# A change to a kernel

A Trainium2 kernel in raw Bass. Each change is traced through the code before it is run; then its result is given, and at the end why.

## The inputs

The reference program's inputs, by name, type and shape:

~~~text
x: float32 [3327, 256]
adj: int32 [3327, 3327]
L0_gnn_W: float32 [256, 256]
L0_gnn_r: float32 [512, 1]
L0_ffn_gate_w: float32 [256, 8]
L0_ffn_gate_b: float32 [8]
L0_ffn_W1: float32 [8, 256, 512]
L0_ffn_b1: float32 [8, 512]
L0_ffn_W2: float32 [8, 512, 256]
L0_ffn_b2: float32 [8, 256]
L1_gnn_weight: float32 [256, 256]
L1_gnn_weight_u: float32 [4, 64, 1]
L1_gnn_weight_v: float32 [4, 64, 1]
L1_gnn_bias: float32 [1, 256]
L1_gnn_proj_w: float32 [256, 256]
L1_gnn_proj_b: float32 [256]
L1_ffn_Wr: float32 [256, 8]
L1_ffn_br: float32 [8]
L1_ffn_ln_g: float32 [8, 256]
L1_ffn_ln_b: float32 [8, 256]
L1_ffn_W1: float32 [8, 256, 1024]
L1_ffn_b1: float32 [8, 1024]
L1_ffn_W2: float32 [8, 1024, 256]
L1_ffn_b2: float32 [8, 256]
~~~

## The kernel

This version passes the check below. Parts that the changes do not touch are left out, as marked.

~~~python
from contextlib import ExitStack
import concourse.bass as bass
from concourse import mybir
ALU = mybir.AluOpType
ACT = mybir.ActivationFunctionType
F32 = mybir.dt.float32
BF16 = mybir.dt.bfloat16
U8 = mybir.dt.uint8
I8 = mybir.dt.int8
U32 = mybir.dt.uint32
F8 = mybir.dt.float8e4
I32 = mybir.dt.int32
AXX = mybir.AxisListType.X
P = 128
NODES = 3327
T = 26
# ... lines 17 to 22 left out
SLOPE = 0.2
PAIRS = T // 2
# ... lines 25 to 27 left out
MASK_WORDS = NP * T // 4
V_AT = MASK_AT + MASK_WORDS
# ... lines 30 to 35 stand in the diff
    def __init__(self, heads, bins, width):
        self.H = heads
        self.HD = D // heads
        self.B = bins
        self.W = width
        self.NQ = 3 if heads > 1 else 2
# ... lines 42 to 46 left out
def program(nc, x_in, adjT, w0T, w0, r0, w1, w1T, uv1, proj_wT, bias1, proj_b1,
            gate0, gate_b0, m0w1, m0b1, m0w2, m0b2, gate1, gate_b1, ln_g1, ln_b1, m1w1, m1b1, m1w2, m1b2,
            qd, xd, xs, out):
    ctx = ExitStack()
    with ctx:
        def sb(name, shape, dt=F32):
            return ctx.enter_context(nc.sbuf_tensor(name, shape, dt))
        def sem(name):
            held.append(nc.alloc_semaphore(name=name))
            return held[-1]
        held = []
        def hand_over():
            got, ones_ = list(held), list(start_at_one)
            held.clear()
            start_at_one.clear()
            return got, ones_
        bank = [ctx.enter_context(nc.psum_tensor(f"bank{i}", [P, 512], F32)) for i in range(8)]
        X = sb("X", [P, T * D])
        arena = sb("arena", [P, ARENA])
        def words(start, n):
            return arena[:, start:start + n]
        mask = words(MASK_AT, MASK_WORDS).bitcast(U8)
        V = words(V_AT, T * VW)
        ident = sb("ident", [P, P])
# ... lines 71 to 75 left out
        s_all = sb("s_all", [P, 2 * 4 * T])
        reach = sb("reach", [P, 8])
        reach_all = sb("reach_all", [P, 8])
# ... lines 79 to 81 left out
        edges = sb("edges", [P, 128])
        found = sb("found", [P, 4 * T])
        m_row = sb("m_row", [P, 4 * T])
        q_cols = sb("q_cols", [P, 3 * 4 * T])
        d_all = sb("d_all", [P, 4 * T])
        neg_sj = sb("neg_sj", [P, 4 * T])
        far = sb("far", [P, 1])
        is_far = sb("is_far", [P, 1], I32)
        ones = sb("ones", [P, P], BF16)
        earlier = sb("earlier", [P, P], BF16)
# ... lines 92 to 103 left out
        x_loaded = sem("x_loaded")
        const_ready = sem("const_ready")
        mask_loaded = [sem("mask_loaded0"), sem("mask_loaded1")]
        def loads_sync(sp):
            for g in range(2):
                sp.dma_start(X[:, g * PAIRS * D:(g + 1) * PAIRS * D].rearrange("p (t d) -> p t d", d=D),
                             x_in[g * PAIRS * P:(g + 1) * PAIRS * P, :].rearrange("(t p) d -> p t d", p=P)
                             ).then_inc(x_loaded, 16)
# ... lines 112 to 114 left out
        def constants_gpsimd(pool):
            pool.memset(ident[:, :], 0.0).then_inc(id_zero, 1)
            pool.wait_ge(id_zero, 1)
            pool.affine_select(out=ident[:, :], in_=ident[:, :], compare_op=ALU.not_equal, fill=1.0, base=0,
# ... lines 119 to 134 left out
            pool.iota(row_id[:, :], [[P, T]], base=1, channel_multiplier=1,
                      allow_small_or_imprecise_dtypes=True).then_inc(const_ready, 1)
# ... lines 137 to 145 stand in the diff
                    pool.dma_start(mask[:, at(c * NP, NP)].rearrange("p (a n) -> p a n", a=2),
                                   adjT[at(c * P, P), :].rearrange("p (a n) -> p a n", a=2)
                                   ).then_inc(mask_loaded[slot], 16)
            load(0, 0)
            load(1, 1)
            with pool.Fori(0, PAIRS // 2 - 1) as g:
                for slot in range(2):
                    pool.wait_ge(mask_loaded[slot], 32 * g + 32)
                    load(2 * g + 2 + slot, slot)
            pool.wait_ge(mask_loaded[0], 32 * 6)
            load(PAIRS - 1, 0)
        class Attention:
            def __init__(self, L, tag):
                self.L, self.tag = L, tag
                H, B = L.H, L.B
# ... lines 161 to 178 left out
                self.above = words(k, T * H * B // 2).bitcast(BF16)
                k += T * H * B // 2
# ... lines 181 to 186 stand in the diff
                RW = L.NQ * H * L.W
                self.rows = [words(k + r * RW, RW) for r in range(2)]
# ... lines 189 to 204 left out
                self.w_loaded = sem(tag + "w_loaded")
# ... lines 206 to 209 left out
                self.rstd_ready = sem(tag + "rstd_ready")
                self.wvec_ready = sem(tag + "wvec_ready")
# ... lines 212 to 222 stand in the diff
                self.m_steps = sem(tag + "m_steps")
                self.exps = sem(tag + "exps")
# ... lines 225 to 240 stand in the diff
                self.prob_used = [sem(f"{tag}prob_used{s}") for s in range(self.slots)]
                n_exp = len(self.exp_bank)
                self.exp_ready = [sem(f"{tag}exp_ready{k}") for k in range(n_exp)]
# ... lines 244 to 252 left out
                start_at_one.extend(self.tp_ready + self.vp_ready + self.xt_ready + self.vp_free + self.conv_used
                                    + self.rows_free + self.exp_used + self.prob_used + self.banks_free + [self.acc_free])
            def values_sync(self, sp):
                wc = self.w_cols
                mats = [(w0T, w0, r0), (w1, w1T, uv1)][self.L.H > 1]
                nw = self.L.H * self.L.HD
                sp.dma_start(self.wmat.rearrange("p (k n) -> p k n", n=wc)[:, :, 0:nw],
                             mats[0].rearrange("(k p) n -> p k n", p=P)).then_inc(self.w_loaded, 16)
                sp.dma_start(self.wT.rearrange("p (k n) -> p k n", n=D),
                             mats[1].rearrange("(k p) n -> p k n", p=P)).then_inc(self.w_loaded, 16)
                sp.dma_start(self.attn_vec.rearrange("p (k n) -> p k n", k=KC),
                             mats[2].rearrange("(k p) n -> p k n", p=P)).then_inc(self.w_loaded, 16)
                if self.L.H > 1:
                    sp.dma_start(self.proj.rearrange("p (k n) -> p k n", n=D),
                                 proj_wT.rearrange("(k p) n -> p k n", p=P)).then_inc(self.w_loaded, 16)
                    sp.dma_start(self.pbias[:, 0:D], bias1.partition_broadcast(P)).then_inc(self.w_loaded, 16)
                    sp.dma_start(self.pbias[:, D:2 * D], proj_b1.partition_broadcast(P)).then_inc(self.w_loaded, 16)
            def values_vector(self, v):
                L, H = self.L, self.L.H
# ... lines 272 to 277 left out
                if H > 1:
                    v.memset(V.rearrange("p (c n) -> p c n", n=65)[:, :, 64:65], 1.0)
                    v.tensor_tensor(self.pbias[:, 0:D], self.pbias[:, 0:D], self.pbias[:, D:2 * D],
                                    ALU.add).then_inc(self.pb, 1)
                    v.wait_ge(self.pb, 1)
# ... lines 283 to 285 left out
                def norm(i, s):
                    t = 2 * i + s
                    v.wait_ge(self.tp_ready[s], i + 1)
                    v.tensor_scalar(self.xn[s], X[:, at(t * D, D)], mv[:, at(t, 1)], rstd[:, at(t, 1)],
                                    ALU.subtract, ALU.mult).then_inc(self.xn_ready[s], 1)
                def keep(i, s):
                    t = 2 * i + s
                    vb = bank[2 + s]
                    v.wait_ge(self.vp_ready[s], i + 1 + 1)
                    if H > 1:
                        v.tensor_copy(V[:, at(t * VW, VW)].rearrange("p (h n) -> p h n", n=65)[:, :, 0:64],
                                      vb[:, 0:D].rearrange("p (h n) -> p h n", n=64))
                        v.tensor_tensor(X[:, at(t * D, D)], X[:, at(t * D, D)], self.pbias[:, 0:D],
                                        ALU.add).then_inc(self.pb, 1)
                        v.wait_ge(self.pb, t + 2)
# ... lines 301 to 303 left out
                    v.tensor_copy(s_cols[:, at(t, 1), :], vb[:, D:D + 2 * H].rearrange("p (o q) -> p o q", o=1)
                                  ).then_inc(self.vp_free[s], 1)
# ... lines 306 to 313 left out
            def values_scalar(self, a):
                layer_norm_sqrt(a, self)
                with a.Fori(0, PAIRS) as i:
                    for s in range(2):
                        a.wait_ge(self.tp_ready[s], i + 1 + 1)
                        a.wait_ge(self.vp_ready[s], i + 1)
                        a.copy(self.xt[s], bank[s][:, 0:D]).then_inc(self.xt_ready[s], 1)
            def values_tensor(self, pe):
                L, H = self.L, self.L.H
                pe.wait_ge(const_ready, CONSTS)
                pe.wait_ge(self.w_loaded, 48 if H == 1 else 96)
# ... lines 325 to 332 left out
                def turn(i, s):
                    pe.wait_ge(self.xn_ready[s], i + 1)
                    pe.wait_ge(self.xt_ready[s], i + 1)
                    for k in range(KC):
                        last = pe.transpose(bank[s][:, k * P:(k + 1) * P], self.xn[s][:, k * P:(k + 1) * P],
                                            ident[:, :])
                    last.then_inc(self.tp_ready[s], 1)
                def products(i, s):
                    pe.wait_ge(self.xt_ready[s], i + 1 + 1)
                    pe.wait_ge(self.vp_free[s], i + 1)
# ... lines 343 to 350 left out
                    last.then_inc(self.vp_ready[s], 1)
# ... lines 352 to 354 left out
                        turn(i + s, 1 - s)
                        products(i, s)
# ... lines 357 to 364 stand in the diff
                v.tensor_reduce(reach[:, 0:H], sj, AXX, ALU.max).then_inc(self.reach_part, 1)
                v.tensor_reduce(reach[:, H:2 * H], sj, AXX, ALU.min, negate=True).then_inc(self.reach_part, 1)
# ... lines 367 to 376 stand in the diff
                                ).then_inc(self.bin_steps, 1)
                v.wait_ge(self.bin_steps, 2)
                v.tensor_scalar(bin_w[:, 0:H], bin_w[:, 0:H], 1.0 / B, None, ALU.mult).then_inc(self.bin_steps, 1)
                v.wait_ge(self.bin_steps, 3)
                v.scalar_tensor_tensor(out=top_add[:, 0:H], in0=bin_w[:, 0:H], scalar=0.125, in1=s_min[:, 0:H],
                                       op0=ALU.mult, op1=ALU.add).then_inc(self.bin_steps, 1)
                v.wait_ge(const_ready, CONSTS)
                for h in range(H):
                    v.tensor_scalar(edges[:, h * B:(h + 1) * B], bin_no[:, 0:B], bin_w[:, h:h + 1], s_min[:, h:h + 1],
                                    ALU.mult, ALU.add).then_inc(self.edge_ready, 1)
                v.wait_ge(self.edge_ready, H)
                e3 = edges[:, 0:H * B].rearrange("p (h b) -> p h b", b=B)
                above = self.above.rearrange("p (t h b) -> p h t b", h=H, b=B)
                for h in range(H):
                    v.tensor_tensor(above[:, h, :, :],
# ... lines 392 to 397 stand in the diff
                pool.partition_all_reduce(reach_all[:, 0:2 * H], reach[:, 0:2 * H], P, bass.bass_isa.ReduceOp.max
                                          ).then_inc(self.reach_ready, 1)
# ... lines 400 to 405 left out
            def count_scalar(self, a):
                def body(pair, g, half):
                    a.wait_ge(mask_loaded[half], 32 * (g + 1))
                    for s in range(2):
                        a.wait_ge(self.conv_used[s], pair + 1)
                        a.copy(self.conv[s][:, 0:self.CA], mask[:, at((2 * pair + s) * NP, self.CA)]
                               ).then_inc(self.conv_a[s], 1)
                self.count_pairs(a, body)
            def count_vector(self, v):
                def body(pair, g, half):
                    v.wait_ge(mask_loaded[half], 32 * (g + 1))
                    for s in range(2):
                        v.wait_ge(self.conv_used[s], pair + 1)
                        v.tensor_copy(self.conv[s][:, self.CA:NP],
                                      mask[:, at((2 * pair + s) * NP + self.CA, NP - self.CA)]
                                      ).then_inc(self.conv_v[s], 1)
                self.count_pairs(v, body)
            def count_tensor(self, pe):
                H, B = self.L.H, self.L.B
                HB = H * B
                per = 512 // HB
                nb = -(-T // per)
                pe.wait_ge(self.edge_ready, H)
                for b in range(nb):
                    pe.matmul(bank[b][:, :], zeros[:, 0:P], zeros[:, :], start=True, stop=True)
                pe.wait_ge(self.above_ready, H)
                with pe.Fori(0, PAIRS) as pair:
                    for s in range(2):
                        pe.wait_ge(self.conv_a[s], pair + 1)
                        pe.wait_ge(self.conv_v[s], pair + 1)
                        for t in range(T):
                            last = pe.matmul(bank[t // per][:, t % per * HB:(t % per + 1) * HB],
                                             self.conv[s][:, t * P:(t + 1) * P],
                                             self.above[:, at((2 * pair + s) * HB, HB)],
                                             start=False, stop=False, skip_group_check=True)
                        last.then_inc(self.conv_used[s], 1)
            def rows_vector(self, v):
                L, H, B = self.L, self.L.H, self.L.B
                HB, HT = H * B, H * T
                per = 512 // HB
                nb = -(-T // per)
                for s in range(2):
                    v.wait_ge(self.conv_used[s], PAIRS + 1)
                for b in range(nb):
                    n = min(per, T - b * per) * HB
                    v.tensor_scalar(self.cpos[:, b * per * HB:b * per * HB + n], bank[b][:, 0:n], 0.0, None, ALU.is_gt
                                    ).then_inc(self.cpos_done, 1)
                v.wait_ge(self.cpos_done, nb)
                f3 = found[:, 0:HT].rearrange("p (h t) -> p h t", t=T)
                for h in range(H):
                    v.tensor_reduce(f3[:, h, :], self.cpos.rearrange("p (t h b) -> p h t b", h=H, b=B)[:, h, :, :],
                                    AXX, ALU.add).then_inc(self.found_done, 1)
                v.wait_ge(self.found_done, H)
                for h in range(H):
                    v.tensor_scalar(m_row[:, h * T:(h + 1) * T], found[:, h * T:(h + 1) * T], bin_w[:, h:h + 1],
                                    top_add[:, h:h + 1], ALU.mult, ALU.add).then_inc(self.top_done, 1)
                v.wait_ge(self.top_done, H)
                si = s_all[:, HT:2 * HT]
                m = m_row[:, 0:HT]
                v.tensor_tensor(m, si, m, ALU.add).then_inc(self.m_steps, 1)
                v.wait_ge(self.m_steps, 1)
                v.scalar_tensor_tensor(out=found[:, 0:HT], in0=m, scalar=SLOPE, in1=m, op0=ALU.mult, op1=ALU.max
                                       ).then_inc(self.m_steps, 1)
                v.wait_ge(self.m_steps, 2)
# ... lines 470 to 498 stand in the diff
                    for r in range(2):
                        body(2 * bp + r, bp, r, self.nt)
                body(self.L.blocks, self.L.blocks // 2, 0, self.L.tail // P)
            def attend_sync(self, sp):
                L = self.L
                q_all = qd[0:L.NQ * L.H * T, :].rearrange("(r t) p -> r (t p)", t=T)
# ... lines 505 to 510 left out
            def attend_scalar(self, a):
                L, H = self.L, self.L.H
                def body(b, bp, r, nt):
                    a.wait_ge(self.rows_loaded[r], 16 * (bp + 1))
                    with a.Fori(0, PAIRS) as i:
                        for s in range(2):
                            for h in range(H):
                                a.wait_ge(self.exp_used[h], b * T + 2 * i + s + 1)
                                a.activation(self.exp_bank[h][:, 0:nt * P], self.rows[r][:, h * L.W:h * L.W + nt * P],
                                             ACT.Exp, bias=s_all[:, at(h * T + 2 * i + s, 1)]
                                             ).then_inc(self.exp_ready[h], 1)
                self.each_block(a, body)
            def attend_vector(self, v):
                L, H, W = self.L, self.L.H, self.L.W
                def body(b, bp, r, nt):
                    w = nt * P
                    rows = self.rows[r]
                    with v.Fori(0, PAIRS) as i:
                        for s in range(2):
                            c = 2 * i + s
                            v.wait_ge(self.prob_used[s], b * PAIRS + i + 1)
                            for h in range(H):
                                v.wait_ge(self.exp_ready[h], b * T + c + 1)
                                v.scalar_tensor_tensor(
                                    out=self.prob[s][:, h * W:h * W + w], in0=rows[:, (H + h) * W:(H + h) * W + w],
                                    scalar=d_all[:, at(h * T + c, 1)], in1=self.exp_bank[h][:, 0:w],
                                    op0=ALU.mult, op1=ALU.max).then_inc(self.exp_used[h], 1)
                                v.scalar_tensor_tensor(
# ... lines 539 to 541 left out
                                    op0=ALU.not_equal, op1=ALU.mult).then_inc(self.live_ready, 1)
# ... lines 543 to 560 left out
                    for n in range(nt):
                        t = b * self.nt + n
                        for h in range(H):
                            xh = X[:, at(t * D + h * 64, 64)]
                            last = v.scalar_tensor_tensor(out=xh, in0=bank[n][:, h * 65:h * 65 + 64],
# ... lines 566 to 571 left out
            def attend_tensor(self, pe):
                L, H, W = self.L, self.L.H, self.L.W
# ... lines 574 to 597 left out
            def single_scalar(self, a):
                def body(b, bp, r, nt):
                    a.wait_ge(self.rows_loaded[r], 16 * (bp + 1))
                    def chunk(c, q, i):
                        s, used = q % 2, b * PAIRS + 2 * i + q // 2
                        a.wait_ge(self.exp_used[s], used + 1)
                        a.activation(self.exp_bank[s][:, 0:nt * P], self.rows[r][:, 0:nt * P], ACT.Exp,
                                     bias=s_all[:, at(c, 1)]).then_inc(self.exp_ready[s], 1)
                    self.each_chunk(a, chunk)
                self.each_block(a, body)
            def single_vector(self, v):
                L, W, nt_ = self.L, self.L.W, self.nt
                def larger(b, r, nt, c, q, i):
                    w, s, used = nt * P, q % 2, b * PAIRS + 2 * i + q // 2
                    v.wait_ge(self.prob_used[q], b * (7 - q // 2) + i + 1)
                    v.wait_ge(self.exp_ready[s], used + 1)
                    v.scalar_tensor_tensor(out=self.prob[q][:, 0:w], in0=self.rows[r][:, W:W + w],
                                           scalar=d_all[:, at(c, 1)], in1=self.exp_bank[s][:, 0:w],
                                           op0=ALU.mult, op1=ALU.max).then_inc(self.exp_used[s], 1)
# ... lines 617 to 648 left out
                B = L.blocks
# ... lines 650 to 656 left out
            def single_tensor(self, pe):
                L = self.L
# ... lines 659 to 679 left out
            def gelu_vector(self, v):
                with v.Fori(0, PAIRS) as i:
                    v.wait_ge(self.out_ready, i + 1)
                    xs = X[:, at(i * 2 * D, 2 * D)]
                    v.tensor_tensor(xs, xs, self.attn_out[:, at(i * 2 * D, 2 * D)], ALU.add
# ... lines 685 to 692 left out
        class Signed:
# ... lines 694 to 701 left out
            def __init__(self, A, tag):
# ... lines 703 to 720 left out
                self.sums = words(k, self.NT * 2 * self.HC)
                k += self.NT * 2 * self.HC
# ... lines 723 to 728 stand in the diff
                self.parts_used = [sem(f"{tag}parts_used{s}") for s in range(2)]
                self.row_loaded = [sem(f"{tag}row_loaded{r}") for r in range(2)]
# ... lines 731 to 746 left out
            def row_sync(self, sp):
                H = self.H
                flat = qd.rearrange("r p -> (r p)")
                with sp.Fori(0, H) as h:
# ... lines 751 to 753 left out
                                     flat[at(((2 * H + h) * T) * P + (2 * j + r) * self.W, nt * P)]
                                     .partition_broadcast(P)).then_inc(self.row_loaded[r], 16)
# ... lines 756 to 763 stand in the diff
                        def step(c, chunks, slot, nth):
                            a.wait_ge(self.sign_used[slot], nth + 1)
                            a.sem_inc(self.waited["a"], 1)
                            for q in range(chunks):
                                last = a.activation(self.sign[slot].bitcast(I8)[:, q * W:q * W + nt * P],
                                                    self.row[r][:, 0:nt * P], ACT.Sign,
                                                    bias=s_all[:, at(h * T + c + q, 1)])
# ... lines 771 to 780 left out
            def scale(self, eng, who, h, slot, first, last, before):
                HC, steps = self.HC, self.scale_steps[who]
                f = self.scaled[who].rearrange("p (k c x) -> p k c x", k=2, c=2)
                with eng.Fori(first, last) as i:
# ... lines 785 to 788 left out
                    for kind, e in enumerate((self.exp_sj, d_all)):
                        last_ = eng.tensor_tensor(f[:, kind, :, :], vals,
                                                  e[:, at(h * T + 2 * i, 2)].rearrange("p (c o) -> p c o", o=1)
                                                  .to_broadcast([P, 2, HC]), ALU.mult)
                    last_.then_inc(steps, 1)
                    eng.wait_ge(steps, done + 1)
                    for g in range(2):
# ... lines 796 to 800 left out
                        eng.tensor_tensor(sub_out, f, out_[:, :, :, g, :], ALU.subtract).then_inc(steps, 1)
                        eng.wait_ge(steps, done + 2 * g + 3)
            def scale_gpsimd(self, pool):
                n = PAIRS - self.FIRST
                for h in range(self.H):
                    if h == 0:
                        pool.wait_ge(self.exp_ready, 2)
# ... lines 808 to 810 left out
                    self.scale(pool, 0, h, h % 2, self.FIRST if h == 0 else 0, PAIRS, before)
                    total = 5 * (n + h * PAIRS)
                    pool.wait_ge(self.scale_steps[0], total)
# ... lines 814 to 819 stand in the diff
                v.sem_inc(self.first_ready, 1)
                m32 = words(MASK_AT, MASK_WORDS).bitcast(U32)
# ... lines 822 to 837 left out
                def add_parts(h, k, j, r, nt):
                    base = (h * 7 + k) * 7
                    st = self.fold_steps
                    v.wait_ge(self.block_done[r], h * (4 - r) + j + 1)
                    for n in range(nt):
                        last = v.tensor_reduce(self.sums[:, n * 2 * HC:(n + 1) * 2 * HC]
                                               .rearrange("p (k x) -> p k x", k=2),
                                               bank[r * NT + n][:, 0:6 * HC]
                                               .rearrange("p (k g x) -> p k x g", k=2, g=3), AXX, ALU.add)
                    last.then_inc(st, 1)
                    v.wait_ge(st, base + 1)
                    v.sem_inc(self.bank_free[r], 1)
                    s4 = self.sums[:, 0:nt * 2 * HC].rearrange("p (n k x) -> p n k x", n=nt, k=2)
                    ac = q_cols[:, 0:2 * H * T].rearrange("p (k q) -> p q k", k=2)[:, at(h * T + k * NT, nt), :]
                    v.tensor_tensor(s4, s4, ac.rearrange("p n (k o) -> p n k o", o=1).to_broadcast([P, nt, 2, HC]),
                                    ALU.mult).then_inc(st, 1)
                def add_output(h, k, j, r, nt):
                    base = (h * 7 + k) * 7
                    st = self.fold_steps
                    s4 = self.sums[:, 0:nt * 2 * HC].rearrange("p (n k x) -> p n k x", n=nt, k=2)
                    v.wait_ge(st, base + 2)
                    v.tensor_tensor(s4[:, :, 0, :], s4[:, :, 0, :], s4[:, :, 1, :], ALU.add).then_inc(st, 1)
                    v.wait_ge(st, base + 3)
                    dn = s4[:, :, 0, HC - 1]
                    v.scalar_tensor_tensor(out=den[:, 0:nt], in0=dn, scalar=0.0, in1=dn, op0=ALU.is_equal,
                                           op1=ALU.add).then_inc(st, 1)
                    v.wait_ge(st, base + 4)
                    v.reciprocal(rden[:, 0:nt], den[:, 0:nt]).then_inc(st, 1)
                    v.wait_ge(st, base + 5)
                    o = s4[:, :, 0, 0:64]
                    v.tensor_tensor(o, o, rden[:, 0:nt].rearrange("p (n o) -> p n o", o=1)
                                    .to_broadcast([P, nt, 64]), ALU.mult).then_inc(st, 1)
                    v.wait_ge(st, base + 6)
                    xh = X[:, at(k * NT * D, nt * D)].rearrange("p (n d) -> p n d", d=D)[:, :, at(h * 64, 64)]
                    v.tensor_tensor(xh, xh, o, ALU.add).then_inc(st, 1)
                    v.wait_ge(st, base + 7)
# ... lines 874 to 933 left out
        class Experts:
            def __init__(self, hidden, tag, weights_at, scratch_at, second_norm):
# ... lines 936 to 1052 left out
                self.cnt_done = sem(tag + "cnt_done")
# ... lines 1054 to 1059 left out
                self.w_loaded = sem(tag + "w_loaded")
# ... lines 1061 to 1121 left out
            def route_vector(self, v):
# ... lines 1123 to 1135 left out
                scale = rstd[:, :]
                if self.second_norm:
# ... lines 1138 to 1143 left out
                    scale = self.scale_x
# ... lines 1145 to 1242 left out
            def route_scalar(self, a):
# ... lines 1244 to 1253 left out
                for half in range(2):
# ... lines 1255 to 1258 left out
                    if half == 0:
                        a.wait_ge(self.picked, 3)
                        a.activation(self.posx, self.posx, ACT.Exp).then_inc(self.exps, 1)
                        a.activation(self.e2, self.e2, ACT.Exp).then_inc(self.exps, 1)
                if self.second_norm:
                    self.fold_scalar(a)
            def route_tensor(self, pe):
                pe.wait_ge(self.loaded, 32)
                def turn(i, s):
                    pe.wait_ge(self.xn_ready[s], i + 2)
                    pe.wait_ge(self.xt_ready[s], i + 1)
# ... lines 1270 to 1272 left out
                    last.then_inc(self.tp_ready[s], 1)
                def logits_of(i, s):
                    pe.wait_ge(self.xt_ready[s], i + 2)
# ... lines 1276 to 1291 left out
                pe.matmul(bank[4][:, 0:T * E], ones[:, :], self.routed, start=True, stop=True
                          ).then_inc(self.cnt_done, 1)
# ... lines 1294 to 1320 left out
            def tiles_gpsimd(self, pool, total):
# ... lines 1322 to 1327 left out
                for g in range(RUN_TILES):
# ... lines 1329 to 1335 left out
                    pool.indirect_dma_start(total[:, :],
                                            bass.IndirectOffsetOnAxis(ap=slot_row[:, g:g + 1], axis=0),
                                            self.ry[g % 2], None, compute_op=ALU.add).then_inc(self.added, 16)
                pool.wait_ge(self.added, 16 * RUN_TILES)
            def tiles_tensor(self, pe):
# ... lines 1341 to 1353 left out
                pe.wait_ge(self.w_loaded, 16 * 4)
# ... lines 1355 to 1386 left out
            def tiles_scalar(self, a):
                for s in range(2):
                    a.wait_ge(self.tx_ready[s], 2)
                    a.copy(self.rxt[s], bank[4][:, 0:D]).then_inc(self.xgt_ready[s], 1)
                with a.Fori(0, RUN_TILES // 2) as i:
                    for s in range(2):
# ... lines 1393 to 1399 left out
                        a.copy(self.rxt[s], bank[4][:, 0:D]).then_inc(self.xgt_ready[s], 1)
            def tiles_vector(self, v):
                HID = self.HID
                def add_bias(e, s, use):
                    v.wait_ge(self.h_ready[s], use + 2)
                    for b in range(self.HB):
                        last = v.tensor_tensor(self.hid[:, b * 512:(b + 1) * 512], bank[b][:, :],
# ... lines 1407 to 1428 left out
            def fold_tensor(self, pe, first, last):
                HID = self.HID
                pe.wait_ge(self.w_loaded, 16 * 4)
# ... lines 1432 to 1444 left out
            def fold_scalar(self, a):
                HID = self.HID
                with a.Fori(0, E // 2) as i:
                    for s in range(2):
# ... lines 1449 to 1453 left out
                        for k in range(KC):
                            wv = self.W1[:, at(e * (KC * HID) + k * HID, HID)]
                            a.activation(wv, wv, ACT.Identity, scale=self.ln_g[:, at(e * KC + k, 1)])
# ... lines 1457 to 1460 left out
        def layer_norm_stats(v, sems, nth=1):
# ... lines 1462 to 1466 left out
            st = stats[:, :].rearrange("p (t k) -> p t k", k=6)
            half_sum, half_diff, m2 = mv[:, 0:T], mv[:, T:2 * T], mv[:, 2 * T:3 * T]
            v.tensor_tensor(half_sum, st[:, :, 1], st[:, :, 4], ALU.add).then_inc(sems.aggr, 1)
            v.tensor_tensor(half_diff, st[:, :, 1], st[:, :, 4], ALU.subtract).then_inc(sems.aggr, 1)
            v.tensor_tensor(m2, st[:, :, 2], st[:, :, 5], ALU.add).then_inc(sems.aggr, 1)
            v.wait_ge(sems.aggr, 6 * nth - 3)
            v.tensor_scalar(half_sum, half_sum, 0.5, None, ALU.mult).then_inc(sems.aggr, 1)
            v.scalar_tensor_tensor(out=half_diff, in0=half_diff, scalar=0.25, in1=half_diff, op0=ALU.mult,
                                   op1=ALU.mult).then_inc(sems.aggr, 1)
            v.wait_ge(sems.aggr, 6 * nth - 1)
            v.scalar_tensor_tensor(out=m2, in0=m2, scalar=1.0 / D, in1=half_diff, op0=ALU.mult, op1=ALU.add
                                   ).then_inc(sems.aggr, 1)
            v.wait_ge(sems.aggr, 6 * nth)
            v.tensor_scalar(rstd[:, :], m2, EPS, None, ALU.add).then_inc(sems.var_ready, 1)
# ... lines 1481 to 1487 left out
        A0 = Attention(L0, "a0_")
# ... lines 1489 to 1492 left out
        with nc.Block() as block:
            @block.sync
# ... lines 1495 to 1503 stand in the diff
            @block.gpsimd
            def _(pool):
                constants_gpsimd(pool)
# ... lines 1507 to 1521 stand in the diff
            @block.scalar
            def _(a):
                A0.values_scalar(a)
                A0.count_scalar(a)
                A0.rows_scalar(a)
            @block.tensor
            def _(pe):
                A0.values_tensor(pe)
                A0.count_tensor(pe)
                A0.rows_tensor(pe)
        X0 = Experts(512, "x0_", V_AT, 38016, False)
        x0_sems, x0_ones = hand_over()
        with nc.Block() as block:
            @block.sync
            def _(sp):
                A0.attend_sync(sp)
                give_ones(sp, x0_ones)
                for t in (xs, xd, out):
                    sp.dma_start(t[NP:NP + P, :], zeros[:, :].bitcast(F32)).then_inc(spare_clean, 16)
                A0.gelu_sync(sp)
                sp.wait_ge(spare_clean, 48)
            @block.vector
            def _(v):
                A0.single_vector(v)
                A0.gelu_vector(v)
            @block.scalar
            def _(a):
                A0.single_scalar(a)
                A0.gelu_scalar(a)
            @block.tensor
            def _(pe):
                A0.single_tensor(pe)
        nc.clear_and_free_semaphores(a0_sems)
        def experts_blocks(X_, total, next_ones, gate_w, gate_b, w1m, b1m, w2m, b2m, ln=None):
            with nc.Block() as block:
                @block.sync
                def _(sp):
                    X_.route_sync(sp, gate_w, gate_b, w1m, w2m, total, ln)
                @block.gpsimd
                def _(pool):
                    X_.route_gpsimd(pool)
                @block.vector
                def _(v):
                    X_.route_vector(v)
                @block.scalar
                def _(a):
                    X_.route_scalar(a)
                @block.tensor
                def _(pe):
                    X_.route_tensor(pe)
            with nc.Block() as block:
                @block.sync
                def _(sp):
                    give_ones(sp, next_ones)
                    X_.tiles_sync(sp, b1m, b2m)
                @block.gpsimd
                def _(pool):
                    X_.tiles_gpsimd(pool, total)
                @block.vector
                def _(v):
                    X_.tiles_vector(v)
                @block.scalar
                def _(a):
                    X_.tiles_scalar(a)
                @block.tensor
                def _(pe):
                    X_.tiles_tensor(pe)
        A1 = Attention(L1, "a1_")
        a1_sems, a1_ones = hand_over()
        a1_sems = [s for s in a1_sems if s not in A1.before_attend]
        experts_blocks(X0, xd, a1_ones, gate0, gate_b0, m0w1, m0b1, m0w2, m0b2)
        with nc.Block() as block:
            @block.sync
            def _(sp):
                X0.back_sync(sp)
            @block.vector
            def _(v):
                m32 = words(MASK_AT, MASK_WORDS).bitcast(U32)
                v.tensor_scalar(m32, m32, 3, None, ALU.logical_shift_left)
        nc.clear_and_free_semaphores(x0_sems)
        nc.all_engine_barrier()
        Q1 = Signed(A1, "q1_")
        q1_sems, q1_ones = hand_over()
        with nc.Block() as block:
            @block.sync
# ... lines 1607 to 1632 stand in the diff
        x1_sems, x1_ones = hand_over()
        with nc.Block() as block:
# ... lines 1635 to 1640 stand in the diff
                give_ones(sp, x1_ones)
            @block.gpsimd
            def _(pool):
                with pool.If(pool.value_load(is_far[0:1, 0:1], min_val=0, max_val=1) < 1):
                    Q1.scale_gpsimd(pool)
# ... lines 1646 to 1663 stand in the diff
        nc.clear_and_free_semaphores(a1_sems + q1_sems)
        experts_blocks(X1, out, [], gate1, gate_b1, m1w1, m1b1, m1w2, m1b2, (ln_g1, ln_b1, m1b1))
def kernel(x, adj, L0_gnn_W, L0_gnn_r, L0_ffn_gate_w, L0_ffn_gate_b, L0_ffn_W1, L0_ffn_b1, L0_ffn_W2, L0_ffn_b2,
# ... lines 1667 to 1712 left out
    qd = nc.dram_tensor("qd", (3 * 4 * T, P), F32, kind="Internal").ap()
# ... lines 1714 to 1718 left out
~~~

## The check

Each version is built for the chip and then run in the instruction-level simulator with its race detector on. The run must end, and the outputs must be finite and agree with the reference within bounds. A version can fail by a data race, a semaphore race, a deadlock, NaN or inf, wrong values, a read of memory that it has not written, or a refusal by the build. The simulator fills memory that was never written with NaN and refuses most reads of bytes that still belong to an earlier tile.

## Change 1, to the kernel above

~~~diff
--- before.py
+++ after.py
@@ -30,6 +30,7 @@
 WORK_AT = V_AT + T * VW
 ARENA = 44184
 QUICK_REACH = 60.0
+QUICK_SPAN = 10.0
 def at(start, size):
     return bass.ds(start, size)
 class Layer:
@@ -137,9 +138,7 @@
             pool.iota(spare_row[:, :], [[1, 1]], base=NP + 1, channel_multiplier=1,
                       allow_small_or_imprecise_dtypes=True).then_inc(const_ready, 1)
         CONSTS = 10
-        def mask_loads_gpsimd(pool, weights_loaded):
-            pool.wait_ge(weights_loaded, 48)
-            pool.wait_ge(x_loaded, 32)
+        def mask_loads_gpsimd(pool):
             def load(pair, slot):
                 for half in range(2):
                     c = 2 * pair + half
@@ -181,6 +180,7 @@
                 self.cpos = words(k, T * H * B)
                 k += T * H * B
                 self.qt = words(k, L.NQ * P)
+                self.own = words(k, P)[0:L.H * T, :]
                 k += L.NQ * P
                 assert k <= ARENA, (tag, k)
                 k = WORK_AT
@@ -212,11 +212,20 @@
                 self.wvec_copied = sem(tag + "wvec_copied")
                 self.reach_part = sem(tag + "reach_part")
                 self.reach_ready = sem(tag + "reach_ready")
+                self.far_steps = sem(tag + "far_steps")
+                self.own_turned = sem(tag + "own_turned")
+                self.own_copied = sem(tag + "own_copied")
+                self.own_stored = sem(tag + "own_stored")
+                self.pb = sem(tag + "pb")
+                self.xn_ready = [sem(f"{tag}xn_ready{s}") for s in range(2)]
+                self.tp_ready = [sem(f"{tag}tp_ready{s}") for s in range(2)]
+                self.xt_ready = [sem(f"{tag}xt_ready{s}") for s in range(2)]
+                self.vp_ready = [sem(f"{tag}vp_ready{s}") for s in range(2)]
+                self.vp_free = [sem(f"{tag}vp_free{s}") for s in range(2)]
+                self.before_attend = list(held)
                 self.bin_steps = sem(tag + "bin_steps")
-                self.far_steps = sem(tag + "far_steps")
                 self.edge_ready = sem(tag + "edge_ready")
                 self.above_ready = sem(tag + "above_ready")
-                self.cnt_done = sem(tag + "cnt_done")
                 self.cpos_done = sem(tag + "cpos_done")
                 self.found_done = sem(tag + "found_done")
                 self.top_done = sem(tag + "top_done")
@@ -225,16 +234,9 @@
                 self.qt_ready = sem(tag + "qt_ready")
                 self.qt_copied = sem(tag + "qt_copied")
                 self.q_stored = sem(tag + "q_stored")
-                self.pb = sem(tag + "pb")
-                self.xn_ready = [sem(f"{tag}xn_ready{s}") for s in range(2)]
-                self.tp_ready = [sem(f"{tag}tp_ready{s}") for s in range(2)]
-                self.xt_ready = [sem(f"{tag}xt_ready{s}") for s in range(2)]
-                self.vp_ready = [sem(f"{tag}vp_ready{s}") for s in range(2)]
-                self.vp_free = [sem(f"{tag}vp_free{s}") for s in range(2)]
                 self.conv_a = [sem(f"{tag}conv_a{s}") for s in range(2)]
                 self.conv_v = [sem(f"{tag}conv_v{s}") for s in range(2)]
                 self.conv_used = [sem(f"{tag}conv_used{s}") for s in range(2)]
-                self.before_attend = list(held)
                 self.rows_loaded = [sem(f"{tag}rows_loaded{s}") for s in range(2)]
                 self.rows_free = [sem(f"{tag}rows_free{s}") for s in range(2)]
                 self.prob_ready = [sem(f"{tag}prob_ready{s}") for s in range(self.slots)]
@@ -357,8 +359,8 @@
                 turn(PAIRS - 1, 1)
                 for s in range(2):
                     products(PAIRS - 1, s)
-            def bins_vector(self, v):
-                L, H, B = self.L, self.L.H, self.L.B
+            def reach_vector(self, v):
+                H = self.L.H
                 sj = s_all[:, 0:H * T].rearrange("p (h t) -> p h t", t=T)
                 for s in range(2):
                     v.wait_ge(self.vp_free[s], PAIRS + 1)
@@ -367,10 +369,9 @@
                 if H > 1:
                     v.tensor_scalar(neg_sj[:, 0:H * T], s_all[:, 0:H * T], -1.0, None, ALU.mult)
                 v.wait_ge(self.reach_ready, 1)
-                if H > 1:
-                    v.tensor_reduce(far[:, :], reach_all[:, 0:2 * H], AXX, ALU.max).then_inc(self.far_steps, 1)
-                    v.wait_ge(self.far_steps, 1)
-                    v.tensor_scalar(is_far[:, :], far[:, :], QUICK_REACH, None, ALU.is_ge)
+            def bins_vector(self, v):
+                L, H, B = self.L, self.L.H, self.L.B
+                sj = s_all[:, 0:H * T].rearrange("p (h t) -> p h t", t=T)
                 v.tensor_tensor(bin_w[:, 0:H], reach_all[:, 0:H], reach_all[:, H:2 * H], ALU.add
                                 ).then_inc(self.bin_steps, 1)
                 v.tensor_scalar(s_min[:, 0:H], reach_all[:, H:2 * H], -1.0, None, ALU.mult
@@ -392,6 +393,32 @@
                                     sj[:, h, :].rearrange("p (t o) -> p t o", o=1).to_broadcast([P, T, B]),
                                     e3[:, h, :].rearrange("p (o b) -> p o b", o=1).to_broadcast([P, T, B]),
                                     ALU.is_ge).then_inc(self.above_ready, 1)
+            def far_vector(self, v):
+                H = self.L.H
+                st = self.far_steps
+                v.tensor_reduce(far[:, :], reach_all[:, 0:2 * H], AXX, ALU.max).then_inc(st, 1)
+                v.tensor_tensor(edges[:, 0:H], reach_all[:, 0:H], reach_all[:, H:2 * H], ALU.add).then_inc(st, 1)
+                v.wait_ge(st, 2)
+                v.tensor_reduce(edges[:, H:H + 1], edges[:, 0:H], AXX, ALU.max).then_inc(st, 1)
+                v.wait_ge(st, 3)
+                v.scalar_tensor_tensor(out=far[:, :], in0=edges[:, H:H + 1], scalar=QUICK_REACH / QUICK_SPAN,
+                                       in1=far[:, :], op0=ALU.mult, op1=ALU.max).then_inc(st, 1)
+                v.wait_ge(st, 4)
+                v.tensor_scalar(is_far[:, :], far[:, :], QUICK_REACH, None, ALU.is_ge)
+            def own_row_tensor(self, pe):
+                HT = self.L.H * T
+                for s in range(2):
+                    pe.wait_ge(self.vp_free[s], PAIRS + 1)
+                pe.transpose(bank[0][0:HT, 0:P], s_all[:, HT:2 * HT], ident[:, :]).then_inc(self.own_turned, 1)
+            def own_row_scalar(self, a):
+                HT = self.L.H * T
+                a.wait_ge(self.own_turned, 1)
+                a.copy(self.own, bank[0][0:HT, 0:P]).then_inc(self.own_copied, 1)
+            def own_row_sync(self, sp):
+                HT = self.L.H * T
+                sp.wait_ge(self.own_copied, 1)
+                sp.dma_start(qd[2 * HT:3 * HT, :], self.own).then_inc(self.own_stored, 16)
+                sp.wait_ge(self.own_stored, 16)
             def bins_gpsimd(self, pool):
                 H = self.L.H
                 pool.wait_ge(self.reach_part, 2)
@@ -470,29 +497,27 @@
                 v.tensor_tensor(q_cols[:, 0:HT], si, found[:, 0:HT], ALU.subtract).then_inc(self.m_steps, 1)
                 v.scalar_tensor_tensor(out=q_cols[:, HT:2 * HT], in0=si, scalar=SLOPE, in1=found[:, 0:HT],
                                        op0=ALU.mult, op1=ALU.subtract).then_inc(self.m_steps, 1)
-                if H > 1:
-                    v.tensor_copy(q_cols[:, 2 * HT:3 * HT], si).then_inc(self.m_steps, 1)
-                for q in range(L.NQ):
+                for q in range(2):
                     v.wait_ge(self.qt_ready, q + 1)
                     last = v.tensor_copy(self.qt[0:HT, q * P:(q + 1) * P], bank[q][0:HT, 0:P]
                                          ).then_inc(self.qt_copied, 1)
             def rows_scalar(self, a):
                 HT = self.L.H * T
                 a.activation(d_all[:, 0:HT], s_all[:, 0:HT], ACT.Exp, scale=SLOPE)
-                a.wait_ge(self.m_steps, 4 if self.L.H == 1 else 5)
+                a.wait_ge(self.m_steps, 4)
                 a.activation(q_cols[:, HT:2 * HT], q_cols[:, HT:2 * HT], ACT.Exp).then_inc(self.exps, 1)
             def rows_tensor(self, pe):
                 HT = self.L.H * T
                 pe.wait_ge(self.exps, 1)
                 pe.wait_ge(self.cpos_done, 1)
-                for q in range(self.L.NQ):
+                for q in range(2):
                     pe.transpose(bank[q][0:HT, 0:P], q_cols[:, q * HT:(q + 1) * HT], ident[:, :]
                                  ).then_inc(self.qt_ready, 1)
             def rows_sync(self, sp):
                 HT = self.L.H * T
-                sp.wait_ge(self.qt_copied, self.L.NQ)
-                sp.dma_start(qd[0:self.L.NQ * HT, :].rearrange("(q r) p -> r q p", r=HT),
-                             self.qt[0:HT, :].rearrange("r (q p) -> r q p", p=P)).then_inc(self.q_stored, 16)
+                sp.wait_ge(self.qt_copied, 2)
+                sp.dma_start(qd[0:2 * HT, :].rearrange("(q r) p -> r q p", r=HT),
+                             self.qt[0:HT, 0:2 * P].rearrange("r (q p) -> r q p", p=P)).then_inc(self.q_stored, 16)
                 sp.wait_ge(self.q_stored, 16)
             def each_block(self, eng, body):
                 with eng.Fori(0, self.L.blocks // 2) as bp:
@@ -723,6 +748,7 @@
                 assert k <= ARENA, k
                 self.exp_sj = neg_sj
                 self.exp_ready = sem(tag + "exp_ready")
+                self.row_steps = sem(tag + "row_steps")
                 self.scale_steps = [sem(tag + "scale_pool"), sem(tag + "scale_dve")]
                 self.parts_ready = [sem(f"{tag}parts_ready{s}") for s in range(2)]
                 self.first_ready = sem(tag + "first_ready")
@@ -756,8 +782,10 @@
                     self.each_block(sp, body)
             def sign_scalar(self, a):
                 H, W = self.H, self.W
+                a.activation(d_all[:, 0:H * T], s_all[:, 0:H * T], ACT.Exp, scale=SLOPE)
                 a.activation(self.exp_sj[:, 0:H * T], s_all[:, 0:H * T], ACT.Exp).then_inc(self.exp_ready, 1)
-                a.activation(q_cols[:, 0:H * T], q_cols[:, 0:H * T], ACT.Exp).then_inc(self.exp_ready, 1)
+                a.wait_ge(self.row_steps, H + 3)
+                a.activation(q_cols[:, 0:2 * H * T], q_cols[:, 0:2 * H * T], ACT.Exp).then_inc(self.exp_ready, 1)
                 with a.Fori(0, H) as h:
                     def body(j, r, nt):
                         b = h * 7 + 2 * j + r
@@ -814,6 +842,18 @@
                     pool.sem_inc(self.parts_ready[h % 2], 1)
             def split_vector(self, v):
                 H, W, NT, HC = self.H, self.W, self.NT, self.HC
+                HT, st = H * T, self.row_steps
+                si, top, low = s_all[:, HT:2 * HT], m_row[:, 0:HT], found[:, 0:HT]
+                for h in range(H):
+                    v.tensor_scalar(top[:, h * T:(h + 1) * T], si[:, h * T:(h + 1) * T], reach_all[:, h:h + 1], None,
+                                    ALU.add).then_inc(st, 1)
+                v.wait_ge(st, H)
+                v.scalar_tensor_tensor(out=low, in0=top, scalar=SLOPE, in1=top, op0=ALU.mult, op1=ALU.max
+                                       ).then_inc(st, 1)
+                v.wait_ge(st, H + 1)
+                v.tensor_tensor(q_cols[:, 0:HT], si, low, ALU.subtract).then_inc(st, 1)
+                v.scalar_tensor_tensor(out=q_cols[:, HT:2 * HT], in0=si, scalar=SLOPE, in1=low, op0=ALU.mult,
+                                       op1=ALU.subtract).then_inc(st, 1)
                 v.wait_ge(self.exp_ready, 2)
                 self.scale(v, 1, 0, 0, 0, self.FIRST, 0)
                 v.wait_ge(self.scale_steps[1], 5 * self.FIRST)
@@ -1495,9 +1535,6 @@
             def _(sp):
                 loads_sync(sp)
                 give_ones(sp, a0_ones[0::2])
-            @block.scalar
-            def _(a):
-                A0.values_sync(a)
             @block.tensor
             def _(pe):
                 give_ones(pe, a0_ones[1::2])
@@ -1507,15 +1544,17 @@
         with nc.Block() as block:
             @block.sync
             def _(sp):
+                A0.values_sync(sp)
                 A0.rows_sync(sp)
             @block.gpsimd
             def _(pool):
-                mask_loads_gpsimd(pool, A0.w_loaded)
+                mask_loads_gpsimd(pool)
                 A0.bins_gpsimd(pool)
             @block.vector
             def _(v):
                 v.wait_ge(x_loaded, 32)
                 A0.values_vector(v)
+                A0.reach_vector(v)
                 A0.bins_vector(v)
                 A0.count_vector(v)
                 A0.rows_vector(v)
@@ -1607,26 +1646,23 @@
             def _(sp):
                 give_ones(sp, q1_ones)
                 A1.values_sync(sp)
-                A1.rows_sync(sp)
+                A1.own_row_sync(sp)
             @block.gpsimd
             def _(pool):
                 A1.bins_gpsimd(pool)
             @block.vector
             def _(v):
                 A1.values_vector(v)
-                A1.bins_vector(v)
-                A1.count_vector(v)
-                A1.rows_vector(v)
+                A1.reach_vector(v)
+                A1.far_vector(v)
             @block.scalar
             def _(a):
                 A1.values_scalar(a)
-                A1.count_scalar(a)
-                A1.rows_scalar(a)
+                A1.own_row_scalar(a)
             @block.tensor
             def _(pe):
                 A1.values_tensor(pe)
-                A1.count_tensor(pe)
-                A1.rows_tensor(pe)
+                A1.own_row_tensor(pe)
         nc.clear_and_free_semaphores(A1.before_attend)
         nc.all_engine_barrier()
         X1 = Experts(1024, "x1_", 0, 40960, True)
@@ -1635,6 +1671,7 @@
             @block.sync
             def _(sp):
                 with sp.If(sp.value_load(is_far[0:1, 0:1], min_val=0, max_val=1) > 0):
+                    A1.rows_sync(sp)
                     A1.attend_sync(sp)
                 with sp.Else():
                     Q1.row_sync(sp)
@@ -1646,18 +1683,25 @@
             @block.vector
             def _(v):
                 with v.If(v.value_load(is_far[0:1, 0:1], min_val=0, max_val=1) > 0):
+                    A1.bins_vector(v)
+                    A1.count_vector(v)
+                    A1.rows_vector(v)
                     A1.attend_vector(v)
                 with v.Else():
                     Q1.split_vector(v)
             @block.scalar
             def _(a):
                 with a.If(a.value_load(is_far[0:1, 0:1], min_val=0, max_val=1) > 0):
+                    A1.count_scalar(a)
+                    A1.rows_scalar(a)
                     A1.attend_scalar(a)
                 with a.Else():
                     Q1.sign_scalar(a)
             @block.tensor
             def _(pe):
                 with pe.If(pe.value_load(is_far[0:1, 0:1], min_val=0, max_val=1) > 0):
+                    A1.count_tensor(pe)
+                    A1.rows_tensor(pe)
                     A1.attend_tensor(pe)
                 with pe.Else():
                     Q1.products_tensor(pe)
~~~

### Trace

1. Hunks in order.
- `QUICK_SPAN = 10.0`: a constant.
- `mask_loads_gpsimd` loses its waits on `w_loaded` (48) and `x_loaded` (32).
- `self.own`: an arena view at the start of `qt`, shape [H·T, 128].
- Semaphores are reordered. `before_attend` is cut earlier; `own_*` are added; `cnt_done` is dropped.
- `bins_vector` is split into `reach_vector` and `bins_vector`; the far test moves to `far_vector` (`far`, `edges`, `is_far`, `far_steps`).
- `own_row_*`: transpose of `s_all[:, HT:2HT]` into `bank[0]`, copy to `own`, store to `qd[2HT:3HT]`.
- `rows_*` handle two q blocks; `m_steps` target is 4.
- `Signed` gains `row_steps`. `sign_scalar` writes `d_all` and exponentiates 2·HT columns of `q_cols`. `split_vector` fills `q_cols`.
- `A0.values_sync` moves from ScalarE in block 1 to SyncE in block 2.
- A1's bins, count and rows stages move under `If(is_far > 0)`.

2. Mask loads. Does the mask DMA now overlap something still being written? The weights live in `wmat`, `wT` and `attn_vec`, and `X` is its own tensor. `mask` is `words(MASK_AT, MASK_WORDS)`, and `WORK_AT` lies past `V`. The offsets of the weight buffers are left out. The removed waits only had the mask writes start after those writes, and the weights are read by TensorE while the mask already streams in the passing order. The regions therefore cannot share bytes. `values_tensor` keeps `pe.wait_ge(self.w_loaded, 48 ...)`, three DMAs of 16, and VectorE keeps `v.wait_ge(x_loaded, 32)`. Readers stay covered.

3. Semaphore lifetimes. `a1_sems` excludes `A1.before_attend`, which is now shorter. `bin_steps`, `edge_ready`, `above_ready`, `cpos_done`, `found_done`, `top_done`, `m_steps`, `exps`, `qt_*`, `q_stored` and `conv_*` stay in `a1_sems` and live into the If block where they are used. They are cleared after it. `far_steps` and `own_*` are used in the first A1 block and are in `before_attend`. `start_at_one` still names the same attributes. `cnt_done` is used in the printed lines only by `Experts`, which defines its own.

4. `far_vector`, H = 4 (buffers of 4·T), HT = 104. `reach_vector` ends with `v.wait_ge(self.reach_ready, 1)`, so `reach_all` is complete. `far_steps` goes to 1 (reduce into `far`) and 2 (`edges[:, 0:4]`); the wait for 2 needs both. The reduce into `edges[:, 4:5]` makes 3, waited for; the merge into `far` makes 4, waited for before `is_far` is written. `edges` is later overwritten by `bins_vector` after `nc.all_engine_barrier()`. Scalar 60/10 = 6, so `is_far` is set when the reach is at least 60 or a head's span is at least 10.

5. `own_row_*`. TensorE waits `vp_free[s] >= 14`: start value 1 plus 13 `keep` increments per slot, the same count as in `reach_vector`. Each increment rides on the last copy into `s_cols`, so the scores are written. Is `bank[0]` free? Its last reader is `a.copy(self.xt[0], bank[0]...)` at i = 12, and `products(12, 0)` waits `xt_ready[0] >= 14` on TensorE before the new transpose. The fp32 output is [104, 128], input [128, 104], from partition 0, the form `rows_tensor` uses. `own_turned` 1 gates the copy, `own_copied` 1 the DMA, and `own_stored` 16 is awaited. `own` may overlap the values scratch (layout left out), but the copy comes after `vp_free` 14, which follows the last products. `qt` reuses those bytes only after the barrier. `qd` has 312 rows; 208..311 fit. `row_sync` and `attend_sync` read them a block later.

6. Far path. `rows_vector` increments `m_steps` four times; `rows_scalar` waits 4. `qt_ready` and `qt_copied` reach 2. `rows_sync` waits `q_stored` 16 before `attend_sync` loads rows, and those loads gate `attend_scalar`. The stages that the barrier used to separate now share a block. `count_tensor` and `attend_tensor` share banks, and `d_all` written in `rows_scalar` is read by `attend_vector`; the latter first waits `exp_ready[h]`, from later ScalarE activations. The `rows` buffers start again at `WORK_AT`; their loads follow `q_stored`, which follows `qt_copied`, `exps` and `m_steps`, the end of all counting. For L0, NQ = 2 and nothing changes in the rows stage.

7. Quick path counts. `row_steps`: four `tensor_scalar` give 4, awaited. `low` gives 5, awaited. The two `q_cols` writes give 7 = H + 3, which `sign_scalar` awaits. VectorE issues these before `v.wait_ge(self.exp_ready, 2)`, so there is no cycle: ScalarE's second increment needs only `row_steps` 7. `m_row`, `found`, `s_all` and `reach_all` are written before they are read. `q_cols[:, 2HT:3HT]` is no longer written; `add_parts` reads only `0:2*H*T`.

8. `d_all` in the quick path. Its writer was `rows_scalar` in the earlier block, behind a barrier; it is now the first activation in `sign_scalar` and carries no increment. Readers are `scale` on GpSimd and VectorE, after `exp_ready >= 2`. Both increments ride on later ScalarE activations. The Trainium skill, page "PSUM — Partial Sum Buffer", states that the ScalarE queue is strict FIFO and that an increment attached to an engine instruction fires at its completion. It warns only against a trailing sequencer instruction, which is not the case here. The kernel leans on the same chain for `last.then_inc(st, 1)` in `add_parts`. Two later activations, one behind a semaphore wait, complete before the value 2 appears. `exp_ready` is waited only at 2 in the printed lines, its final value, so no partial count meets it. `exp_sj` overwrites `neg_sj`, whose VectorE write lies before the barrier.

9. Values. Per head, `top = s_i + max s_j` bounds every score, and `low` is its leaky value. The factors become exp(s_i − low) and exp(0.2·s_i − low), where the second was formerly exponentiated in `rows_scalar` and is now exponentiated once in `sign_scalar`. The shift cancels in `den` normalisation. With span under 10, the true row maximum is within 10 of the bound, so weights are no smaller than about e^-10, well inside fp32. Reach under 60 keeps exp(s_j) finite. How the parts are split (lines 796 to 800) is left out. With span at 10 or more, the far path runs with the arithmetic unchanged.

10. Weighing. No count disagrees, no wait lacks its increments, and every new read has a writer. The riskiest accesses are the read of `d_all` in `scale`, closed by `wait_ge(self.exp_ready, 2)`, and the far path without its former barrier, closed by `sp.wait_ge(self.q_stored, 16)`; that path may now be taken more readily and its TensorE lines are partly left out. The version is expected to pass.

Verdict before the run: it passes the check (chance of passing: 80 in 100).

### Result

The version failed with a data race.

~~~text
PsumBankConflict: PSUM bank conflict (core 0): DVE READ(bank0) and the earlier PE WRITE(bank0) both use PSUM bank 0, partitions 0-31, and nothing orders them: the earlier instruction is PE instruction #3233 and engine DVE is only synchronized with PE instructions through #3231.
Prior Instruction I-8255 :  PE Matmult wait:S[a1_acc_free]>=R[PE_tmp_8252] out=[dt.float32@bank0_set:[[512, 128], [1, 260]]] in=[dt.bfloat16@zeros_set:[[512, 128], [1, 260]], dt.bfloat16@zeros_set:[[512, 128], [1, 128]]] start_tensor_calc=True stop_tensor_calc=True tile_size=(128, 128) tile_position=(0, 0) 
Current Instruction I-5200 : DVE TensorCopy wait:S[a1_qt_ready]>=1 out=[dt.float32@arena_set+39816:[[44184, 104], [1, 128]]] in=[dt.float32@bank0_set:[[512, 104], [1, 128]]]  update:S[a1_qt_copied]++1
~~~

## Trying a fix

In the far path, TensorE runs `rows_tensor` and then `attend_tensor` in one block. The message sets I-8255, a PE matmul over `zeros` into 260 columns of `bank[0]` that waits only for `a1_acc_free`, against I-5200, the DVE copy of `bank[0]` into `qt` in `rows_vector`. That copy waits for `a1_qt_ready` 1, so DVE knows PE through #3231, likely the first transpose; #3233 is the matmul. `acc_free` starts at one, so it holds nothing back. A barrier stood between the two before the change put `A1.rows_tensor(pe)` directly ahead of `A1.attend_tensor(pe)`. TensorE needs both copies finished, `qt_copied` 2, before the accumulators reuse the banks. A wait at the end of `rows_tensor` covers banks 0 and 1 wherever they are reused; the other printed consumers already follow `q_stored`.

~~~diff
--- before.py
+++ after.py
@@ -514,4 +514,5 @@
                     pe.transpose(bank[q][0:HT, 0:P], q_cols[:, q * HT:(q + 1) * HT], ident[:, :]
                                  ).then_inc(self.qt_ready, 1)
+                pe.wait_ge(self.qt_copied, 2)
             def rows_sync(self, sp):
                 HT = self.L.H * T
~~~

The two copies raise `qt_copied` to exactly 2 in either layer, and each needs only a transpose issued before the new wait, so no cycle arises. Every matmul of `attend_tensor` then follows both bank reads. `attend_scalar` and the row loads already follow `q_stored`. What remains is a second conflict in the merged far path or the quick path, whose buffers and some lines are left out; the printed orderings hold, so passing is likely. Chance of passing: 82 in 100.

The patched version passed the check.

The run confirms that the added wait removes the reported conflict; `is_far` is computed as before, so the check, if its inputs are unchanged, still takes the far path. The patched version was not run on a chip. The patch cures the fault and keeps the change. The order between each copy and the next write of its own bank was required. The wait for both copies also holds the first write of bank 0 behind the copy out of bank 1, which that bank does not need, and it adds an unneeded wait in layer 0. That `acc_free` "holds nothing back" rests on a left-out wait value.

## Why change 1 failed

The deciding rule is in the Trainium skill, page "PSUM — Partial Sum Buffer": two engines must not touch one bank × quadrant unordered. On a chip (not run), accesses that met in time would collide, which raises status 1004 and can return wrong data to the read. Before the change, the block's end and `nc.all_engine_barrier()` protected these reads.

The trace in hindsight. Step 6 stood on the spot and left it: "`count_tensor` and `attend_tensor` share banks", after which it closed only `d_all` and the `rows` buffers. No line was given for the banks. Step 10 then called the far path "closed by `sp.wait_ge(self.q_stored, 16)`". That wait by itself holds SyncE alone, and the step named nothing that carries it to the first TensorE write.

The printed code showed where to look: in the failing version `qt_copied` is awaited only in `rows_sync`, and `rows_tensor` ends on a transpose with no later wait. `attend_vector` reads `bank[n][:, h * 65:h * 65 + 64]`, so the attend stage uses those banks again. The body of `attend_tensor` is left out, so it is the message that shows its first write of `bank[0]` coming with no order after the copy. The counts in steps 4, 5 and 7 hold on recount.

To carry over. When a change moves two stages that a barrier separated into one block, list each PSUM bank's last reader in the first stage and find what orders it before the second stage writes the bank. That can be a wait on the writing engine for the reader's semaphore, or for a semaphore whose counted increment comes after that read through other waits, as `exps` does here for the reads of the count banks, or an all-engine barrier kept between the two stages. A wait that the semaphore's starting value already meets gives no such order, and a wait on another engine's queue does not by itself hold the writer.
